# A change to a kernel

A Trainium2 kernel in raw Bass. Each change is traced through the code before it is run; then its result is given, and at the end why.

## The inputs

From the reference program:

~~~python
kernel_name = 'mk_prb_d1_jaxref_r8_c86ae5'
~~~

The reference program's inputs, by name, type and shape:

~~~text
L0_attn_x: float32 [1, 2048, 128]
L0_attn_ln1_g: float32 [128]
L0_attn_ln1_b: float32 [128]
L0_attn_qkv_w: float32 [128, 384]
L0_attn_qkv_b: float32 [384]
L0_attn_gate_w: float32 [128, 128]
L0_attn_gate_b: float32 [128]
L0_attn_out_w: float32 [128, 128]
L0_attn_out_b: float32 [128]
L0_attn_pos_bias: float32 [38, 16]
L0_attn_ln2_g: float32 [128]
L0_attn_ln2_b: float32 [128]
L0_attn_fc1_w: float32 [128, 512]
L0_attn_fc1_b: float32 [512]
L0_attn_fc2_w: float32 [512, 128]
L0_attn_fc2_b: float32 [128]
L0_ffn_router_weight: float32 [8, 128]
L0_ffn_router_bias: float32 [8]
L0_ffn_gate_up_proj: float32 [8, 128, 256]
L0_ffn_gate_up_bias: float32 [8, 256]
L0_ffn_down_proj: float32 [8, 128, 128]
L0_ffn_down_bias: float32 [8, 128]
~~~

## The kernel

This version passes the check below. Parts that the changes do not touch are left out, as marked.

~~~python
import concourse.bass as bass
from concourse import mybir
from contextlib import ExitStack
TOKENS, D = 2048, 128
TILES = TOKENS // 128
QUARTERS, QT = 4, 4
HEADS, HD = 16, 8
HG = HEADS // 4
WINDOW = 64
FF, EXPERTS, INNER = 512, 8, 128
FC = FF // 128
EPS = 1e-5
CLOSED = -1e30
FAR = (48, 64, 96, 128, 192)
NFAR = len(FAR)
LIMIT, ALPHA = 7.0, 1.702
STEPS = 32
C_G1, C_B1, C_G2, C_B2, C_BQ, C_BK, C_GU, C_F1 = 0, 1, 2, 3, 4, 5, 6, 22
N_COLS = C_F1 + FC
R_QKV, R_GATE, R_ROUTER, R_OUT, R_FC2 = 0, 384, 512, 520, 648
N_ROW = 776
def shifted_pieces(n, first_tile):
    a, back = n % 4, n // 4
    out = []
    if a < 4:
        out.append((a, 4, 0, back))
    if a:
        out.append((0, a, 4 - a, back + 1))
    return [(g0, g1, s0, b, max(0, b - first_tile)) for g0, g1, s0, b in out]
def build(nc, x, ident, anti, headmask, before, onehot, cols, row, far_bias, band, w_tok, w_qk_router,
          gate_up, down, down_bias, fc1, fc2, out_w, out):
    fp32, fp32r = mybir.dt.float32, mybir.dt.float32r
    ALU, ACT, AX = mybir.AluOpType, mybir.ActivationFunctionType, mybir.AxisListType
    qkv_dram = nc.dram_tensor("qkv_scratch", (128, 4, 3, TILES, 32), fp32, kind="Internal").ap()
    far_dram = nc.dram_tensor("far_scratch", (QUARTERS, 4, 4, 32, QT * 36), fp32, kind="Internal").ap()
    with ExitStack() as ctx:
        def sb(name, shape, dt=fp32):
            return ctx.enter_context(nc.sbuf_tensor(name, shape, dt))
        def sem(name):
            return ctx.enter_context(nc.semaphore(name))
# ... lines 41 to 58 left out
        cols_sb = sb("cols_sb", [128, N_COLS])
        up_bias1 = sb("up_bias1", [128, EXPERTS])
        row_sb = sb("row_sb", [128, N_ROW])
        far_bias_sb = sb("far_bias_sb", [128, NFAR, HG])
# ... lines 63 to 88 left out
        vbd = sb("vbd", [128, 2, 4 * QT, 32, 4])
        prob = sb("prob", [128, 2, 8, WINDOW])
        prob_t = sb("prob_t", [128, 2, 8, WINDOW])
        mnear = sb("mnear", [128, 2, 8])
# ... lines 93 to 104 left out
        mix_t = xf[:, 0, :]
        g_act = sb("g_act", [128, 2, 512])
        u_act = sb("u_act", [128, 2, 512])
        th_act = sb("th_act", [128, 2, 512])
        rank_a = th_act[:].rearrange("p b n -> p (b n)")
        rank_b = u_act[:].rearrange("p b n -> p (b n)")
        anti_raw = u_act[:, 0, 0:128]
        band_raw = u_act[:, 1, 0:HG * WINDOW].rearrange("p (h w) -> p h w", h=HG)
        hid = vbd[:, :, :, :, :].rearrange("p b s x j -> p b (s x j)").rearrange("p b (f n) -> p b f n", f=FC)
        bank = [ctx.enter_context(nc.psum_tensor(f"bank{i}", [128, 512], fp32)) for i in range(8)]
# ... lines 115 to 123 left out
        names = ("stats_done aggr_done sd_done dve_chain normed x_tr h_tr x_hi x_lo xf_done h_hi h_lo logits_ps "
                 "qk_ps qt_done kt_done tok_ps tok_done gate_pre gate_tanh gate_done split_done consts_done "
                 "zeroed pool_chain logit_sh logit_exp weights_done w_tr w_hi w_lo "
                 "w_hi2 db_done db_hi vbd_done qm_done sfar_done far_sh far_exp mfar_done score_ps near_max "
                 "shifted near_exp sum_done probt_done gate_ps up_ps wrep_ps g_raw u_raw g_half u_clip g_tanh "
                 "glu_done gu_done act_done acc_ps acc_done o_ps o_done lfar_done inv_done ofar_done o_tr mix1 "
                 "mix2 mix_done mix_tr mixt_done attn_ps x1_done bias_added base_done fc1_ps hid_done fc2_ps "
                 "y_done h2_tr h2_aff h2_hi h2_lo stats2 mall_done normed2 w3_zeroed down_ps o_pv").split()
        S = {n: sem(n) for n in names}
        SPLITS = ([(wtok_hi, wtok_lo, 0, 512), (wqk_hi, wqk_lo, 0, 264)]
                  + [(gu_hi, gu_lo, 512 * i, 512) for i in range(4)] + [(fc1_hi, fc1_lo, 0, 512)])
        SPLIT_SRC = [w_tok, w_qk_router] + [gate_up[:, 512 * i:512 * i + 512] for i in range(4)] + [fc1]
        N_GU = 3
        def flat2(t):
            ap = t[:]
            return ap.rearrange("p e n -> p (e n)") if len(t.shape) == 3 else ap
        FAR_SHIFT = (0, 2, 3, 4, 6)
        N_SMALL = 16 * 14
        N_MAT = 16 * 4
        with nc.Block() as block:
# ... lines 144 to 170 left out
                def keys48(q):
                    for j in range(4):
                        for half in range(2):
                            n, r0, rs0 = (1, 16, 0) if half else (2, 0, 16)
                            for g0, g1, s0, back, skip in shifted_pieces(n, QT * q):
                                for w in (1, 2):
                                    dst = kv48[32 * j + r0:32 * j + r0 + 16, q % 2, w - 1, :, :].rearrange(
                                        "p (g t) x -> p g t x", g=4)[:, g0:g1, skip:QT, :]
                                    src = by_g[s0:s0 + g1 - g0, rs0:rs0 + 16, j, w,
                                               QT * q - back + skip:QT * q - back + QT, :]
                                    sp.dma_start(dst, src.rearrange("g r t x -> r g t x")).then_inc(k48_in[q], 16)
# ... lines 182 to 222 left out
            def k48_total(q):
                return 16 * sum(4 * 2 * len(shifted_pieces(n, QT * q)) for n in (1, 2))
            @block.gpsimd
            def _(pool):
                P = nc.gpsimd
                chain = [0]
                def link(ins):
                    chain[0] += 1
                    ins.then_inc(S["pool_chain"], 1)
                    pool.wait_ge(S["pool_chain"], chain[0])
# ... lines 233 to 238 left out
                def split(s):
                    hi, lo, at, n = SPLITS[s]
                    raw = stage[:, s % 2, 0:n]
                    pool.wait_ge(stage_in[s % 2], 16 * (s // 2 + 1))
                    if s == 0:
                        qcols = raw[:, 0:384].rearrange("p (j w x) -> p j w x", j=4, w=3)[:, :, 0, :]
                        link(P.tensor_scalar(qcols, qcols, HD ** -0.5, None, ALU.mult))
                    if s == 1:
                        link(P.tensor_scalar(raw[:, 0:128], raw[:, 0:128], HD ** -0.5, None, ALU.mult))
                    link(P.tensor_copy(flat2(hi)[:, at:at + n], raw))
                    P.tensor_tensor(flat2(lo)[:, at:at + n], raw, flat2(hi)[:, at:at + n].bitcast(fp32),
                                    ALU.subtract).then_inc(S["split_done"], 1)
                split(0)
                split(1)
                pool.wait_ge(small_in, N_SMALL)
                P.tensor_scalar(cols_sb[:, C_BQ:C_BQ + 1], cols_sb[:, C_BQ:C_BQ + 1], HD ** -0.5, None, ALU.mult)
                qrow = row_sb[:, 0:384].rearrange("p (j w x) -> p j w x", j=4, w=3)[:, :, 0, :]
                P.tensor_scalar(qrow, qrow, HD ** -0.5, None, ALU.mult)
                P.tensor_scalar(up_bias1[:], cols_sb[:, C_GU:C_GU + 16].rearrange("p (e h) -> p e h", h=2)[:, :, 1],
                                1.0, None, ALU.add)
                P.tensor_copy(anti_sb[:], anti_raw)
# ... lines 260 to 268 left out
                def far_scores(q):
# ... lines 270 to 275 left out
                    for f, n in enumerate(FAR_SHIFT):
                        if f == 0:
                            last = P.tensor_tensor(pv, qv,
                                                   kv48[:, q % 2, 0, :, :].rearrange("p (g t) x -> p g t x", g=4),
                                                   ALU.mult)
                        else:
                            for g0, g1, s0, back, skip in shifted_pieces(n, QT * q):
# ... lines 283 to 285 left out
                                last = P.tensor_tensor(pv[:, g0:g1, skip:QT, :],
                                                       qv[:, g0:g1, skip:QT, :],
                                                       hg_kv[:, 0, s0:s0 + g1 - g0, t0 + skip:t0 + QT, :], ALU.mult)
                        link(last)
                        p8 = prod[:].rearrange("p (n d) -> p n d", d=HD)
# ... lines 291 to 312 left out
                def far_output(q):
# ... lines 314 to 322 left out
                    for f, n in enumerate(FAR_SHIFT):
                        pf = sfar[:, q % 2, f, :].rearrange("p (g n) -> p g n", g=4)
                        if f == 0:
# ... lines 326 to 328 left out
                            link(P.tensor_tensor(
                                o, sfar[:, q % 2, 0, :].rearrange("p (s h) -> p s h", h=HG).unsqueeze(3).to_broadcast(
                                    [128, 4 * QT, HG, HD]),
                                kv48[:, q % 2, 1, :, :].rearrange("p s (h d) -> p s h d", d=HD), ALU.mult))
                            continue
                        pieces = [p for p in shifted_pieces(n, QT * q) if p[4] < QT]
                        for g0, g1, s0, back, skip in pieces:
                            t0 = QT * q - back
                            last = P.tensor_tensor(
# ... lines 338 to 340 left out
                                hg_kv[:, 1, s0:s0 + g1 - g0, t0 + skip:t0 + QT, :].rearrange(
                                    "p g t (h d) -> p g (t h) d", d=HD), ALU.mult)
                        link(last)
                        for g0, g1, s0, back, skip in pieces:
# ... lines 345 to 354 left out
                P.tensor_tensor(x_sb[:], x_sb[:], row_sb[:, R_FC2:R_FC2 + D].unsqueeze(1).to_broadcast(
                    [128, TILES, D]), ALU.add).then_inc(S["bias_added"], 1)
                P.tensor_scalar(gate[:], gate[:], 0.5, 0.5, ALU.mult, ALU.add).then_inc(S["gate_done"], 1)
                far_scores(1)
                split(len(SPLITS) - 1)
# ... lines 360 to 371 left out
            def _(act):
                A = nc.scalar
                def col(c):
                    return cols_sb[:, c:c + 1]
                act.wait_ge(S["aggr_done"], 1)
                A.activation(sd[:, 0, :], mv[:, :, 1], ACT.Sqrt, bias=EPS).then_inc(S["sd_done"], 1)
                act.wait_ge(S["dve_chain"], 3)
                A.activation(sd[:, 1, :], rs[:, 1, :], ACT.Sqrt, bias=EPS).then_inc(S["sd_done"], 1)
                for q in range(QUARTERS):
                    ts = slice(512 * q, 512 * q + 512)
# ... lines 382 to 389 left out
                    act.wait_ge(S["qk_ps"], 2 * q + 1)
                    A.activation(qt[:, ts], bank[2][:], ACT.Identity, bias=col(C_BQ)).then_inc(S["qt_done"], 1)
                    act.wait_ge(S["qk_ps"], 2 * q + 2)
                    A.activation(kt[:, 32 + 512 * q:32 + 512 * q + 512], bank[3][:], ACT.Identity,
                                 bias=col(C_BK)).then_inc(S["kt_done"], 1)
                act.wait_ge(S["logit_sh"], 1)
                A.activation(logit[:], logit[:], ACT.Exp).then_inc(S["logit_exp"], 1)
                for q in range(QUARTERS):
                    act.wait_ge(S["gate_pre"], QT * q + QT)
                    t = slice(QT * q, QT * q + QT)
                    A.activation(gate[:, t, :], gate[:, t, :], ACT.Tanh, scale=0.5).then_inc(S["gate_tanh"], 1)
                act.wait_ge(small_in, N_SMALL)
                act.wait_ge(S["zeroed"], 1)
                A.copy(db3[0:8, :], db_raw[:])
                A.copy(db3[32:40, :], db_raw[:]).then_inc(S["db_hi"], 1)
                act.wait_ge(S["w3_zeroed"], 1)
                for q in range(QUARTERS):
                    ts = slice(512 * q, 512 * q + 512)
                    act.wait_ge(S["w_tr"], q + 1)
                    A.copy(w3[0:8, ts], bank[7][0:8, :])
                    A.copy(w3[64:72, ts], bank[7][0:8, :]).then_inc(S["w_hi"], 1)
                def v_blocks(q):
                    act.wait_ge(hg_in[q], 16 * 12)
                    if q >= 2:
                        act.wait_ge(S["o_pv"], 8 * (q - 1) + 4)
                    for j in range(4):
                        last = A.copy(vbd[32 * j:32 * j + 32, q % 2, :, :, j].rearrange("p (g t) x -> p g (t x)", g=4),
                                      hg_kv[32 * j:32 * j + 32, 1, :, QT * q:QT * q + QT, :].rearrange(
                                          "p g t x -> p g (t x)"))
                    last.then_inc(S["vbd_done"], 1)
                def near_out(c):
                    act.wait_ge(S["o_pv"], 4 * c + 4)
                    if c == 0:
                        act.wait_ge(qkv_out[QUARTERS - 1], 16)
                    if c >= 4 and c % 2 == 0:
                        act.wait_ge(S["o_tr"], c // 2 - 1)
                    A.copy(onear[:, (c // 2) % 2, 256 * (c % 2):256 * (c % 2) + 256], bank[2][:, 0:256]
                           ).then_inc(S["o_done"], 1)
                def far_weights(q):
                    act.wait_ge(S["far_sh"], q + 1)
                    A.activation(sfar[:, q % 2, :, :], sfar[:, q % 2, :, :], ACT.Exp).then_inc(S["far_exp"], 1)
                def mix_evac(q):
                    act.wait_ge(S["mix_tr"], q + 1)
                    A.copy(mix_t, bank[7][:]).then_inc(S["mixt_done"], 1)
                v_blocks(0)
                for i in range(STEPS):
                    e = i % EXPERTS
                    act.wait_ge(S["gate_ps"], i + 1)
                    if i >= 2:
                        act.wait_ge(S["glu_done"], i - 1)
                    A.activation(g_act[:, i % 2, :], bank[3][:], ACT.Identity,
                                 bias=col(C_GU + 2 * e)).then_inc(S["g_raw"], 1)
                    act.wait_ge(S["up_ps"], i + 1)
                    if i >= 2:
                        act.wait_ge(S["down_ps"], i - 1)
                    A.activation(u_act[:, i % 2, :], bank[4][:], ACT.Identity,
                                 bias=up_bias1[:, e:e + 1]).then_inc(S["u_raw"], 1)
                    act.wait_ge(S["shifted"], i + 1)
                    if i >= 2:
                        act.wait_ge(S["probt_done"], i - 1)
                    A.activation(prob[:, i % 2, :, :], prob[:, i % 2, :, :], ACT.Exp).then_inc(S["near_exp"], 1)
                    act.wait_ge(S["g_half"], i + 1)
                    A.activation(th_act[:, i % 2, :], g_act[:, i % 2, :], ACT.Tanh, scale=ALPHA).then_inc(S["g_tanh"], 1)
                    if i % 4 == 1 and i > 4:
                        near_out(i // 4 - 1)
                    if i % 8 == 1 and i > 8:
                        far_weights(i // 8 - 1)
                    if i % 8 == 5 and i // 8 < QUARTERS - 1:
                        v_blocks(i // 8 + 1)
                    if i % 8 == 6 and i > 8:
                        mix_evac(i // 8 - 1)
                near_out(7)
                far_weights(3)
                mix_evac(3)
                act.wait_ge(S["stats2"], 1)
                A.activation(sd[:, 0, :], mv[:, :, 1], ACT.Sqrt, bias=EPS).then_inc(S["sd_done"], 1)
                for q in range(QUARTERS):
                    act.wait_ge(S["h2_aff"], q + 1)
                    A.copy(xt_hi[:, 512 * q:512 * q + 512], xf[:, q % 2, :]).then_inc(S["h2_hi"], 1)
                    for f in range(FC):
                        act.wait_ge(S["fc1_ps"], FC * q + f + 1)
                        if q >= 2 and f == 0:
                            act.wait_ge(S["fc2_ps"], q - 1)
                        A.activation(hid[:, q % 2, f, :], bank[2 + f][:], ACT.Gelu,
                                     bias=col(C_F1 + f)).then_inc(S["hid_done"], 1)
            @block.vector
            def _(dve):
                V = nc.vector
                chain = [0]
                def link(ins):
                    chain[0] += 1
                    ins.then_inc(S["dve_chain"], 1)
                    dve.wait_ge(S["dve_chain"], chain[0])
                def col(c):
                    return cols_sb[:, c:c + 1]
                for t in range(TILES):
                    if t % QT == 0:
                        dve.wait_ge(x_in[t // QT], 16)
                    last = V.bn_stats(stats[:, t, :], x_sb[:, t, :])
                last.then_inc(S["stats_done"], 1)
                dve.wait_ge(S["stats_done"], 1)
                for t in range(TILES):
                    last = V.bn_aggr(mv[:, t, :], stats[:, t, :])
                last.then_inc(S["aggr_done"], 1)
                dve.wait_ge(S["sd_done"], 1)
                link(V.reciprocal(rs[:, 0, :], sd[:, 0, :]))
                link(V.tensor_tensor(rs[:, 1, :], mv[:, :, 1], rs[:, 0, :], ALU.mult))
                link(V.tensor_tensor(rs[:, 1, :], rs[:, 1, :], rs[:, 0, :], ALU.mult))
                for t in range(TILES):
                    last = V.tensor_scalar(xn0[:, t, :], x_sb[:, t, :], mv[:, t, 0:1], rs[:, 0, t:t + 1],
                                           ALU.subtract, ALU.mult)
                dve.wait_ge(S["sd_done"], 2)
                link(V.reciprocal(rs[:, 2, :], sd[:, 1, :]))
                link(V.tensor_tensor(rs[:, 3, :], rs[:, 2, :], rs[:, 0, :], ALU.mult))
                for t in range(TILES):
                    last = V.tensor_scalar(gate[:, t, :], x_sb[:, t, :], mv[:, t, 0:1], rs[:, 3, t:t + 1],
                                           ALU.subtract, ALU.mult)
                    if t % QT == QT - 1:
                        last.then_inc(S["normed"], 1)
                dve.wait_ge(small_in, N_SMALL)
                def operands(q):
                    ts = slice(512 * q, 512 * q + 512)
                    dve.wait_ge(S["h_tr"], q + 1)
                    if q >= 2:
                        dve.wait_ge(S["h_lo"], q - 1)
                    V.tensor_scalar(xf[:, q % 2, :], bank[1][:], col(C_G1), col(C_B1), ALU.mult, ALU.add
                                    ).then_inc(S["xf_done"], 1)
                    dve.wait_ge(S["x_hi"], q + 1)
# ... lines 518 to 544 left out
                link(V.tensor_tensor(logit[:], bank[6][:, 0:TILES * EXPERTS].rearrange("p (t e) -> p t e", e=EXPERTS),
                                     row_sb[:, R_ROUTER:R_ROUTER + EXPERTS].unsqueeze(1).to_broadcast(
                                         [128, TILES, EXPERTS]), ALU.add))
                link(V.tensor_reduce(logit_m[:, 0, :], logit[:], AX.X, ALU.max))
                V.tensor_tensor(logit[:], logit[:], logit_m[:, 0, :].unsqueeze(2).to_broadcast(
                    [128, TILES, EXPERTS]), ALU.subtract).then_inc(S["logit_sh"], 1)
# ... lines 551 to 557 left out
                link(V.tensor_tensor(equal, equal, before_sb[:].rearrange("p (a b) -> p a b", a=EXPERTS).unsqueeze(1)
                                     .to_broadcast([128, TILES, EXPERTS, EXPERTS]), ALU.mult))
                link(V.tensor_tensor(greater, e4t, e4, ALU.is_gt))
                link(V.tensor_tensor(equal, equal, greater, ALU.add))
# ... lines 562 to 566 left out
                link(V.tensor_scalar(rank, rank, 2.0, None, ALU.is_lt))
                link(V.tensor_tensor(rank, rank, logit[:].rearrange("p t e -> p (t e)"), ALU.mult))
                V.tensor_tensor(rank_a[:, 0:TILES * EXPERTS].rearrange("p (t e) -> p t e", e=EXPERTS),
                                rank.rearrange("p (t e) -> p t e", e=EXPERTS),
                                logit_m[:, 2, :].unsqueeze(2).to_broadcast([128, TILES, EXPERTS]), ALU.mult
                                ).then_inc(S["normed2"], 1)
                dve.wait_ge(S["db_hi"], 1)
# ... lines 574 to 580 left out
                def masked_q(c):
                    dve.wait_ge(S["qt_done"], c // 2 + 1)
                    if c >= 2:
                        dve.wait_ge(S["score_ps"], 4 * (c - 1))
                    for j in range(4):
                        last = V.tensor_scalar(qm[:, c % 2, j, :], qt[:, 256 * c:256 * c + 256],
                                               headmask_sb[:, j:j + 1], None, ALU.mult)
                    last.then_inc(S["qm_done"], 1)
                def far_max(q):
                    dve.wait_ge(S["sfar_done"], q + 1)
                    V.tensor_reduce(mfar[:, q % 2].rearrange("p g t h -> p (g t h)"),
                                    sfar[:, q % 2, :, :].rearrange("p f n -> p n f"), AX.X, ALU.max
                                    ).then_inc(S["mfar_done"], 1)
                def sums_and_transpose(i):
                    c, h = i // 4, i % 4
                    q, tl = c // 2, 2 * (c % 2)
                    dve.wait_ge(S["near_exp"], i + 1)
                    if i >= 2:
                        dve.wait_ge(S["o_pv"], i - 1)
                    V.tensor_reduce(lsum[:, q % 2, :, tl:tl + 2, h].rearrange("p g t -> p t g"),
                                    prob[:, i % 2].rearrange("p (t g) w -> p t g w", t=2), AX.X, ALU.add
                                    ).then_inc(S["sum_done"], 1)
                    V.transpose(prob_t[:, i % 2].rearrange("p s w -> p (s w)"),
                                prob[:, i % 2].rearrange("p s w -> p (s w)")).then_inc(S["probt_done"], 1)
                def expert_out(i):
                    dve.wait_ge(S["g_tanh"], i + 1)
                    V.scalar_tensor_tensor(out=th_act[:, i % 2, :], in0=th_act[:, i % 2, :], scalar=1.0,
                                           in1=g_act[:, i % 2, :], op0=ALU.add, op1=ALU.mult).then_inc(S["glu_done"], 1)
                    dve.wait_ge(S["glu_done"], i + 1)
                    V.tensor_tensor(u_act[:, i % 2, :], th_act[:, i % 2, :], u_act[:, i % 2, :], ALU.mult
                                    ).then_inc(S["gu_done"], 1)
                    dve.wait_ge(S["gu_done"], i + 1)
                    dve.wait_ge(S["wrep_ps"], i + 1)
                    V.tensor_tensor(u_act[:, i % 2, :], u_act[:, i % 2, :], bank[5][:], ALU.mult
                                    ).then_inc(S["act_done"], 1)
                def acc_out(q):
                    dve.wait_ge(S["down_ps"], EXPERTS * (q + 1))
                    t = slice(QT * q, QT * q + QT)
                    if q == 0:
                        dve.wait_ge(S["bias_added"], 1)
                    V.tensor_tensor(x_sb[:, t, :], x_sb[:, t, :], bank[6][:].rearrange("p (t c) -> p t c", c=D),
                                    ALU.add).then_inc(S["acc_done"], 1)
                def far_sum(q):
                    dve.wait_ge(S["far_exp"], q + 1)
                    if q >= 2:
                        dve.wait_ge(far_out[q - 2], 64)
                    dve.wait_ge(S["sum_done"], 8 * q + 8)
                    link(V.tensor_reduce(lfar[:, q % 2, :], sfar[:, q % 2, :, :].rearrange("p f n -> p n f"),
                                         AX.X, ALU.add))
                    link(V.tensor_tensor(lfar[:, q % 2, :], lfar[:, q % 2, :],
                                         lsum[:, q % 2].rearrange("p g t h -> p (g t h)"), ALU.add))
                    if q == 0:
                        dve.wait_ge(S["zeroed"], 1)
                    V.reciprocal(ofar[:, q % 2, :, 32:36], lfar[:, q % 2, :].rearrange("p (s h) -> p s h", h=HG)
                                 ).then_inc(S["inv_done"], 1)
                def mix_heads(q):
                    t = slice(QT * q, QT * q + QT)
                    dve.wait_ge(far_in[q], 16)
                    dve.wait_ge(S["o_tr"], q + 1)
                    if q >= 1:
                        dve.wait_ge(S["mix_tr"], q)
                    if q == 0:
                        dve.wait_ge(S["gate_done"], 1)
                    V.tensor_tensor(mix, bank[7][:].rearrange("p (t x j) -> p t x j", t=QT, j=4),
                                    ofar_tok[:, :, :, 0:32].rearrange("p j t x -> p t x j"), ALU.add
                                    ).then_inc(S["mix1"], 1)
                    dve.wait_ge(S["mix1"], q + 1)
                    for tt in range(QT):
                        last = V.tensor_tensor(
                            mix[:, tt].rearrange("p (h d) j -> p h d j", d=HD),
                            mix[:, tt].rearrange("p (h d) j -> p h d j", d=HD),
                            ofar_tok[:, :, tt, 32:36].rearrange("p j h -> p h j").unsqueeze(2).to_broadcast(
                                [128, HG, HD, 4]), ALU.mult)
                    last.then_inc(S["mix2"], 1)
                    dve.wait_ge(S["mix2"], q + 1)
                    V.tensor_tensor(mix.rearrange("p t x j -> p t (x j)"), mix.rearrange("p t x j -> p t (x j)"),
                                    gate[:, t, :], ALU.mult).then_inc(S["mix_done"], 1)
                def residual(q):
                    t = slice(QT * q, QT * q + QT)
                    dve.wait_ge(S["attn_ps"], q + 1)
                    V.tensor_tensor(xn0[:, t, :], xn0[:, t, :], bank[7][:].rearrange("p (t c) -> p t c", c=D),
                                    ALU.add).then_inc(S["x1_done"], 1)
                    dve.wait_ge(S["x1_done"], q + 1)
                    for tt in range(QT * q, QT * q + QT):
                        last = V.bn_stats(stats[:, tt, :], xn0[:, tt, :])
                    last.then_inc(S["stats_done"], 1)
                masked_q(0)
                far_max(0)
                for i in range(STEPS):
                    c, h = i // 4, i % 4
                    q, tl = c // 2, 2 * (c % 2)
                    dve.wait_ge(S["score_ps"], i + 1)
                    V.tensor_reduce(mnear[:, i % 2, :], bank[i % 2][:].rearrange("p (s w) -> p s w", w=WINDOW),
                                    AX.X, ALU.max).then_inc(S["near_max"], 1)
                    dve.wait_ge(S["near_max"], i + 1)
                    if i % 8 == 0:
                        dve.wait_ge(S["mfar_done"], q + 1)
                        if q >= 2:
                            dve.wait_ge(S["far_sh"], q - 1)
                    mv_ = mall[:, q % 2, :, tl:tl + 2, h].rearrange("p g t -> p t g")
                    V.tensor_tensor(mv_, mnear[:, i % 2, :].rearrange("p (t g) -> p t g", t=2),
                                    mfar[:, q % 2, :, tl:tl + 2, h].rearrange("p g t -> p t g"), ALU.max
                                    ).then_inc(S["mall_done"], 1)
                    dve.wait_ge(S["mall_done"], i + 1)
                    if i >= 2:
                        dve.wait_ge(S["near_exp"], i - 1)
                    V.tensor_tensor(prob[:, i % 2].rearrange("p (t g) w -> p t g w", t=2),
                                    bank[i % 2][:].rearrange("p (t g w) -> p t g w", t=2, w=WINDOW),
                                    mv_.unsqueeze(3).to_broadcast([128, 2, 4, WINDOW]), ALU.subtract
                                    ).then_inc(S["shifted"], 1)
                    dve.wait_ge(S["g_raw"], i + 1)
                    V.tensor_scalar(g_act[:, i % 2, :], g_act[:, i % 2, :], LIMIT, 0.5, ALU.min, ALU.mult
                                    ).then_inc(S["g_half"], 1)
                    dve.wait_ge(S["u_raw"], i + 1)
                    V.tensor_scalar(u_act[:, i % 2, :], u_act[:, i % 2, :], 1.0 - LIMIT, 1.0 + LIMIT, ALU.max, ALU.min
                                    ).then_inc(S["u_clip"], 1)
                    if i >= 1:
                        sums_and_transpose(i - 1)
                        expert_out(i - 1)
                    if h == 1 and c + 1 < 8:
                        masked_q(c + 1)
                    if i % 8 == 1 and i > 8:
                        acc_out(q - 1)
                    if i % 8 == 2 and i > 8:
                        far_sum(q - 1)
                    if i % 8 == 5 and q + 1 < QUARTERS:
                        far_max(q + 1)
                    if i % 8 == 5 and q >= 1:
                        mix_heads(q - 1)
                    if i % 8 == 7 and q >= 1:
                        residual(q - 1)
                sums_and_transpose(STEPS - 1)
                expert_out(STEPS - 1)
                acc_out(3)
                far_sum(3)
                mix_heads(3)
                residual(3)
                dve.wait_ge(S["stats_done"], 1 + QUARTERS)
                for t in range(TILES):
                    last = V.bn_aggr(mv[:, t, :], stats[:, t, :])
                last.then_inc(S["stats2"], 1)
                dve.wait_ge(S["sd_done"], 3)
                link(V.reciprocal(rs[:, 0, :], sd[:, 0, :]))
                for q in range(QUARTERS):
                    for t in range(QT * q, QT * q + QT):
                        last = V.tensor_scalar(gate[:, t, :], xn0[:, t, :], mv[:, t, 0:1], rs[:, 0, t:t + 1],
                                               ALU.subtract, ALU.mult)
                    last.then_inc(S["normed"], 1)
                def ffn_operands(q):
                    ts = slice(512 * q, 512 * q + 512)
                    dve.wait_ge(S["h2_tr"], q + 1)
                    if q >= 2:
                        dve.wait_ge(S["h2_lo"], q - 1)
                    V.tensor_scalar(xf[:, q % 2, :], bank[q % 2][:], col(C_G2), col(C_B2), ALU.mult, ALU.add
                                    ).then_inc(S["h2_aff"], 1)
                    dve.wait_ge(S["h2_hi"], q + 1)
                    V.tensor_tensor(xt_lo[:, ts], xf[:, q % 2, :], xt_hi[:, ts].bitcast(fp32), ALU.subtract
                                    ).then_inc(S["h2_lo"], 1)
                def ffn_out(q):
                    t = slice(QT * q, QT * q + QT)
                    dve.wait_ge(S["fc2_ps"], q + 1)
                    dve.wait_ge(S["base_done"], q + 1)
                    V.tensor_tensor(x_sb[:, t, :], x_sb[:, t, :], bank[6 + q % 2][:].rearrange("p (t c) -> p t c", c=D),
                                    ALU.add).then_inc(S["y_done"], 1)
                ffn_operands(0)
                for q in range(1, QUARTERS):
                    ffn_operands(q)
                    ffn_out(q - 1)
                ffn_out(3)
            @block.tensor
            def _(pe):
                E = nc.tensor
                def three(out_ap, w_hi, w_lo, m_hi, m_lo, start=True):
                    E.matmul(out_ap, w_hi, m_hi, start=start, stop=False)
                    E.matmul(out_ap, w_lo, m_hi, start=False, stop=False)
                    return E.matmul(out_ap, w_hi, m_lo, start=False, stop=True)
                def transposes(q):
                    pe.wait_ge(S["normed"], q + 1)
                    if q >= 1:
                        pe.wait_ge(S["x_lo"], q)
                        pe.wait_ge(S["xf_done"], q)
                    for tt in range(QT):
                        last = E.transpose(bank[0][:, 128 * tt:128 * tt + 128], xn0[:, QT * q + tt, :], ident_sb[:])
                    last.then_inc(S["x_tr"], 1)
                    for tt in range(QT):
                        last = E.transpose(bank[1][:, 128 * tt:128 * tt + 128], gate[:, QT * q + tt, :], ident_sb[:])
                    last.then_inc(S["h_tr"], 1)
# ... lines 768 to 799 left out
                for q in range(QUARTERS):
# ... lines 801 to 806 left out
                    last.then_inc(S["w_tr"], 1)
                def scores(i):
                    c, h = i // 4, i % 4
                    b = bank[i % 2]
                    if h == 0:
                        pe.wait_ge(S["qm_done"], c + 1)
                        pe.wait_ge(S["kt_done"], c // 2 + 1)
                    if i == 0:
                        pe.wait_ge(S["consts_done"], 1)
                        pe.wait_ge(S["x_lo"], QUARTERS)
                        pe.wait_ge(S["xf_done"], QUARTERS)
                        pe.wait_ge(S["zeroed"], 1)
                    if i >= 2:
                        pe.wait_ge(S["shifted"], i - 1)
                    n0 = 0
                    if c == 0:
                        E.matmul(b[:, 0:WINDOW], anti_sb[:], band0_hi[:, h, :], start=True, stop=False,
                                 skip_group_check=True)
                        E.matmul(b[:, 32:WINDOW], anti_sb[:], band_lo[:, h, 32:], start=False, stop=False,
                                 skip_group_check=True)
                        n0 = 1
                    n = 8 - n0
                    for k, part in enumerate((band_hi, band_lo)):
                        E.matmul(b[:, WINDOW * n0:512].rearrange("p (s w) -> p s w", w=WINDOW), anti_sb[:],
                                 part[:, h, :].unsqueeze(1).to_broadcast([128, n, WINDOW]),
                                 start=(k == 0 and n0 == 0), stop=False, skip_group_check=True)
                    for s in range(8):
                        for j in range(4):
                            last = E.matmul(b[32 * j:32 * j + 32, WINDOW * s:WINDOW * s + WINDOW],
                                            qm[32 * h:32 * h + 32, c % 2, j, 32 * s:32 * s + 32],
                                            kt[32 * h:32 * h + 32, 256 * c + 32 * s:256 * c + 32 * s + WINDOW],
                                            start=False, stop=True, skip_group_check=True,
                                            tile_position=(32 * h, 32 * j))
                    last.then_inc(S["score_ps"], 1)
                def weighted_v(i):
                    c, h = i // 4, i % 4
                    if h == 0:
                        pe.wait_ge(S["vbd_done"], c // 2 + 1)
                        if c >= 1:
                            pe.wait_ge(S["o_done"], c)
                    pe.wait_ge(S["probt_done"], i + 1)
                    if i == 0:
                        pe.wait_ge(S["qt_done"], QUARTERS)
                    for s in range(8):
                        st = 8 * c + s
                        for half in range(2):
                            kst = st - 1 + half
                            if kst < 0:
                                continue
                            slot, tile, g = (kst // 16) % 2, (kst // 4) % QT, kst % 4
                            last = E.matmul(bank[2][32 * h:32 * h + 32, 32 * s:32 * s + 32],
                                            vbd[:, slot, QT * g + tile, 8 * h:8 * h + 8, :].rearrange("p x j -> p (x j)"),
                                            prob_t[:, i % 2, s, 32 * half:32 * half + 32],
                                            start=(half == 0 or st == 0), stop=(half == 1), skip_group_check=True,
                                            tile_position=(0, 32 * h))
                    last.then_inc(S["o_pv"], 1)
                def experts_in(i):
                    q, e = i // EXPERTS, i % EXPERTS
                    ts = slice(512 * q, 512 * q + 512)
                    if i == 0:
                        pe.wait_ge(S["kt_done"], QUARTERS)
                        pe.wait_ge(S["gate_pre"], TILES)
                    if q == 0 and e % 2 == 0:
                        pe.wait_ge(S["split_done"], N_GU + e // 2)
                    for half, done, b, free in ((0, "gate_ps", 3, "g_raw"), (1, "up_ps", 4, "u_raw")):
                        if i >= 1:
                            pe.wait_ge(S[free], i)
                        ws = slice(INNER * half, INNER * half + INNER)
                        three(bank[b][:], gu_hi[:, e, ws], gu_lo[:, e, ws], xt_hi[:, ts], xt_lo[:, ts]
                              ).then_inc(S[done], 1)
                def weight_rows(i):
                    q, e = i // EXPERTS, i % EXPERTS
                    if e == 0:
                        pe.wait_ge(S["w_lo"], q + 1)
                    if i >= 1:
                        pe.wait_ge(S["act_done"], i)
                    E.matmul(bank[5][:], onehot_sb[:, e, :], w3[0:40, 512 * q:512 * q + 512], start=True, stop=True
                             ).then_inc(S["wrep_ps"], 1)
                def experts_out(i):
                    q, e = i // EXPERTS, i % EXPERTS
                    if e == 0:
                        if q == 0:
                            pe.wait_ge(S["db_done"], 1)
                            pe.wait_ge(S["logit_sh"], 1)
                        else:
                            pe.wait_ge(S["acc_done"], q)
                        for tt in range(QT):
                            t = QT * q + tt
                            E.matmul(bank[6][:, 128 * tt:128 * tt + 128], w3[:, 128 * t:128 * t + 128], db3[:],
                                     start=(tt == 0), stop=False, skip_group_check=True)
                    pe.wait_ge(S["act_done"], i + 1)
                    for tt in range(QT):
                        last = E.matmul(bank[6][:, 128 * tt:128 * tt + 128], u_act[:, i % 2, 128 * tt:128 * tt + 128],
                                        down_sb[:, e, :], start=False, stop=(e == EXPERTS - 1), skip_group_check=True)
                    last.then_inc(S["down_ps"], 1)
                def heads_to_tokens(q):
                    pe.wait_ge(S["o_done"], 2 * q + 2)
                    if q == 0:
                        pe.wait_ge(S["w_lo"], QUARTERS)
                    else:
                        pe.wait_ge(S["x1_done"], q)
                    for tt in range(QT):
                        last = E.transpose(bank[7][:, 128 * tt:128 * tt + 128],
                                           onear[:, q % 2, 128 * tt:128 * tt + 128], ident_sb[:])
                    last.then_inc(S["o_tr"], 1)
                def mix_to_channels(q):
                    pe.wait_ge(S["mix_done"], q + 1)
                    for tt in range(QT):
                        last = E.transpose(bank[7][:, 128 * tt:128 * tt + 128],
                                           mix[:, tt].rearrange("p x j -> p (x j)"), ident_sb[:])
                    last.then_inc(S["mix_tr"], 1)
                def attention_out(q):
                    if q == 0:
                        pe.wait_ge(mat_in, 32)
                    pe.wait_ge(S["mixt_done"], q + 1)
                    for tt in range(QT):
                        last = E.matmul(bank[7][:, 128 * tt:128 * tt + 128], mix_t[:, 128 * tt:128 * tt + 128],
                                        outw_sb[:], start=True, stop=True)
                    last.then_inc(S["attn_ps"], 1)
                for i in range(STEPS):
                    scores(i)
                    experts_in(i)
                    if i >= 1:
                        weighted_v(i - 1)
                        experts_out(i - 1)
                    weight_rows(i)
                    if i % 8 == 4 and i > 8:
                        heads_to_tokens(i // 8 - 1)
                    if i % 8 == 6 and i > 8:
                        mix_to_channels(i // 8 - 1)
                    if i % 8 == 7 and i > 8:
                        attention_out(i // 8 - 1)
                weighted_v(STEPS - 1)
                experts_out(STEPS - 1)
                heads_to_tokens(3)
                mix_to_channels(3)
                attention_out(3)
                def ffn_transposes(q):
                    pe.wait_ge(S["normed"], QUARTERS + q + 1)
                    if q >= 2:
                        pe.wait_ge(S["h2_aff"], q - 1)
                    for tt in range(QT):
                        last = E.transpose(bank[q % 2][:, 128 * tt:128 * tt + 128], gate[:, QT * q + tt, :], ident_sb[:])
                    last.then_inc(S["h2_tr"], 1)
                def ffn_up(q):
                    ts = slice(512 * q, 512 * q + 512)
                    pe.wait_ge(S["h2_lo"], q + 1)
                    for f in range(FC):
                        if q >= 1:
                            pe.wait_ge(S["hid_done"], FC * (q - 1) + f + 1)
                        ws = slice(128 * f, 128 * f + 128)
                        three(bank[2 + f][:], fc1_hi[:, ws], fc1_lo[:, ws], xt_hi[:, ts], xt_lo[:, ts]
                              ).then_inc(S["fc1_ps"], 1)
                def ffn_down(q):
                    pe.wait_ge(S["hid_done"], FC * q + FC)
                    if q == 0:
                        pe.wait_ge(S["acc_done"], QUARTERS)
                    if q >= 2:
                        pe.wait_ge(S["y_done"], q - 1)
                    for tt in range(QT):
                        for f in range(FC):
                            last = E.matmul(bank[6 + q % 2][:, 128 * tt:128 * tt + 128],
                                            hid[:, q % 2, f, 128 * tt:128 * tt + 128], fc2_sb[:, f, :],
                                            start=(f == 0), stop=(f == FC - 1))
                    last.then_inc(S["fc2_ps"], 1)
                pe.wait_ge(S["split_done"], len(SPLITS))
                ffn_transposes(0)
# ... lines 974 to 979 left out
def kernel(**inputs):
# ... lines 981 to 987 left out
    def by_group(w):
        return w.reshape(w.shape[:-1] + (4, 4, 8)).swapaxes(-1, -2).reshape(w.shape)
# ... lines 990 to 1004 left out
    before = (np.arange(8)[None, :] < np.arange(8)[:, None]).astype(f32).reshape(1, 64)
# ... lines 1006 to 1016 left out
    aps = [nc.dram_tensor(k, v.shape, mybir.dt.from_np(v.dtype), kind="ExternalInput").ap() for k, v in arrays.items()]
    y = nc.dram_tensor("y", (TOKENS, D), mybir.dt.float32, kind="ExternalOutput").ap()
# ... lines 1019 to 1022 left out
~~~

## The check

Each version is built for the chip and then run in the instruction-level simulator with its race detector on. The run must end, and the outputs must be finite and agree with the reference within bounds. A version can fail by a data race, a semaphore race, a deadlock, NaN or inf, wrong values, a read of memory that it has not written, or a refusal by the build. The simulator fills memory that was never written with NaN and refuses most reads of bytes that still belong to an earlier tile.

## Change 1, to the kernel above

~~~diff
--- before.py
+++ after.py
@@ -432,25 +432,27 @@
                     act.wait_ge(S["mix_tr"], q + 1)
                     A.copy(mix_t, bank[7][:]).then_inc(S["mixt_done"], 1)
                 v_blocks(0)
-                for i in range(STEPS):
-                    e = i % EXPERTS
-                    act.wait_ge(S["gate_ps"], i + 1)
-                    if i >= 2:
-                        act.wait_ge(S["glu_done"], i - 1)
-                    A.activation(g_act[:, i % 2, :], bank[3][:], ACT.Identity,
-                                 bias=col(C_GU + 2 * e)).then_inc(S["g_raw"], 1)
-                    act.wait_ge(S["up_ps"], i + 1)
-                    if i >= 2:
-                        act.wait_ge(S["down_ps"], i - 1)
-                    A.activation(u_act[:, i % 2, :], bank[4][:], ACT.Identity,
-                                 bias=up_bias1[:, e:e + 1]).then_inc(S["u_raw"], 1)
-                    act.wait_ge(S["shifted"], i + 1)
-                    if i >= 2:
-                        act.wait_ge(S["probt_done"], i - 1)
-                    A.activation(prob[:, i % 2, :, :], prob[:, i % 2, :, :], ACT.Exp).then_inc(S["near_exp"], 1)
-                    act.wait_ge(S["g_half"], i + 1)
-                    A.activation(th_act[:, i % 2, :], g_act[:, i % 2, :], ACT.Tanh, scale=ALPHA).then_inc(S["g_tanh"], 1)
-                    if i % 4 == 1 and i > 4:
+                for i in range(STEPS + 1):
+                    if i < STEPS:
+                        act.wait_ge(S["shifted"], i + 1)
+                        A.activation(prob[:, i % 2, :, :], prob[:, i % 2, :, :], ACT.Exp).then_inc(S["near_exp"], 1)
+                    if i >= 1:
+                        act.wait_ge(S["g_half"], i)
+                        A.activation(th_act[:, (i - 1) % 2, :], g_act[:, (i - 1) % 2, :], ACT.Tanh, scale=ALPHA
+                                     ).then_inc(S["g_tanh"], 1)
+                    if i < STEPS:
+                        e = i % EXPERTS
+                        act.wait_ge(S["gate_ps"], i + 1)
+                        if i >= 2:
+                            act.wait_ge(S["glu_done"], i - 1)
+                        A.activation(g_act[:, i % 2, :], bank[3][:], ACT.Identity,
+                                     bias=col(C_GU + 2 * e)).then_inc(S["g_raw"], 1)
+                        act.wait_ge(S["up_ps"], i + 1)
+                        if i >= 2:
+                            act.wait_ge(S["down_ps"], i - 1)
+                        A.activation(u_act[:, i % 2, :], bank[4][:], ACT.Identity,
+                                     bias=up_bias1[:, e:e + 1]).then_inc(S["u_raw"], 1)
+                    if i % 4 == 2 and i > 4:
                         near_out(i // 4 - 1)
                     if i % 8 == 1 and i > 8:
                         far_weights(i // 8 - 1)
@@ -664,6 +666,13 @@
                     for tt in range(QT * q, QT * q + QT):
                         last = V.bn_stats(stats[:, tt, :], xn0[:, tt, :])
                     last.then_inc(S["stats_done"], 1)
+                def clips(i):
+                    dve.wait_ge(S["g_raw"], i + 1)
+                    V.tensor_scalar(g_act[:, i % 2, :], g_act[:, i % 2, :], LIMIT, 0.5, ALU.min, ALU.mult
+                                    ).then_inc(S["g_half"], 1)
+                    dve.wait_ge(S["u_raw"], i + 1)
+                    V.tensor_scalar(u_act[:, i % 2, :], u_act[:, i % 2, :], 1.0 - LIMIT, 1.0 + LIMIT, ALU.max, ALU.min
+                                    ).then_inc(S["u_clip"], 1)
                 masked_q(0)
                 far_max(0)
                 for i in range(STEPS):
@@ -683,35 +692,32 @@
                                     ).then_inc(S["mall_done"], 1)
                     dve.wait_ge(S["mall_done"], i + 1)
                     if i >= 2:
-                        dve.wait_ge(S["near_exp"], i - 1)
+                        dve.wait_ge(S["probt_done"], i - 1)
                     V.tensor_tensor(prob[:, i % 2].rearrange("p (t g) w -> p t g w", t=2),
                                     bank[i % 2][:].rearrange("p (t g w) -> p t g w", t=2, w=WINDOW),
                                     mv_.unsqueeze(3).to_broadcast([128, 2, 4, WINDOW]), ALU.subtract
                                     ).then_inc(S["shifted"], 1)
-                    dve.wait_ge(S["g_raw"], i + 1)
-                    V.tensor_scalar(g_act[:, i % 2, :], g_act[:, i % 2, :], LIMIT, 0.5, ALU.min, ALU.mult
-                                    ).then_inc(S["g_half"], 1)
-                    dve.wait_ge(S["u_raw"], i + 1)
-                    V.tensor_scalar(u_act[:, i % 2, :], u_act[:, i % 2, :], 1.0 - LIMIT, 1.0 + LIMIT, ALU.max, ALU.min
-                                    ).then_inc(S["u_clip"], 1)
                     if i >= 1:
+                        clips(i - 1)
                         sums_and_transpose(i - 1)
                         expert_out(i - 1)
                     if h == 1 and c + 1 < 8:
                         masked_q(c + 1)
-                    if i % 8 == 1 and i > 8:
+                    if i % 8 == 2 and i > 8:
                         acc_out(q - 1)
                     if i % 8 == 2 and i > 8:
                         far_sum(q - 1)
                     if i % 8 == 5 and q + 1 < QUARTERS:
                         far_max(q + 1)
-                    if i % 8 == 5 and q >= 1:
+                    if i % 8 == 6 and q >= 1:
                         mix_heads(q - 1)
-                    if i % 8 == 7 and q >= 1:
-                        residual(q - 1)
+                    if i % 8 == 0 and q >= 2:
+                        residual(q - 2)
+                clips(STEPS - 1)
                 sums_and_transpose(STEPS - 1)
                 expert_out(STEPS - 1)
                 acc_out(3)
+                residual(2)
                 far_sum(3)
                 mix_heads(3)
                 residual(3)
@@ -923,21 +929,22 @@
                         last = E.matmul(bank[7][:, 128 * tt:128 * tt + 128], mix_t[:, 128 * tt:128 * tt + 128],
                                         outw_sb[:], start=True, stop=True)
                     last.then_inc(S["attn_ps"], 1)
-                for i in range(STEPS):
-                    scores(i)
-                    experts_in(i)
-                    if i >= 1:
-                        weighted_v(i - 1)
-                        experts_out(i - 1)
-                    weight_rows(i)
-                    if i % 8 == 4 and i > 8:
+                for i in range(STEPS + 2):
+                    if i < STEPS:
+                        scores(i)
+                    if i >= 2:
+                        weighted_v(i - 2)
+                        experts_out(i - 2)
+                    if 1 <= i <= STEPS:
+                        weight_rows(i - 1)
+                    if i < STEPS:
+                        experts_in(i)
+                    if i % 8 == 5 and i > 8:
                         heads_to_tokens(i // 8 - 1)
                     if i % 8 == 6 and i > 8:
                         mix_to_channels(i // 8 - 1)
                     if i % 8 == 7 and i > 8:
                         attention_out(i // 8 - 1)
-                weighted_v(STEPS - 1)
-                experts_out(STEPS - 1)
                 heads_to_tokens(3)
                 mix_to_channels(3)
                 attention_out(3)
~~~

### Trace

1. The diff, hunk by hunk.
 - ACT loop: `range(STEPS + 1)`. Each trip is now Exp(i) on `prob`, Tanh(i-1) into `th_act`, then the Identity evacuations of banks 3 and 4 into `g_act` and `u_act`. The Exp loses its wait on `probt_done`. `near_out` moves from `i % 4 == 1` to `i % 4 == 2`.
 - DVE, new `clips(i)`: `g_act`, `u_act`, waits on `g_raw` and `u_raw`, increments of `g_half` and `u_clip`.
 - DVE loop: the write of `prob` waits on `probt_done` instead of `near_exp`. Clips run one step late. `acc_out` moves to `i % 8 == 2`, `mix_heads` to 6, `residual` to the next trip with `i % 8 == 0`. After the loop come `clips(31)` and `residual(2)`.
 - PE loop: `range(STEPS + 2)`, in the order scores(i), weighted_v(i-2), experts_out(i-2), weight_rows(i-1), experts_in(i). `heads_to_tokens` moves to `i % 8 == 5`. Banks 0 to 7.

2. Can Exp(i) run over `prob` still being read? The DVE write of slot i%2 now has `dve.wait_ge(S["probt_done"], i - 1)`, so transpose i-2 has finished. Exp waits for `shifted` at i+1, which comes after that write. For i = 2 the wait is `probt_done` 1, from `sums_and_transpose(0)` in DVE trip 1. In trip 31 it is 30, from trip 30. The removed ACT wait is covered.

3. Does `clips(i-1)` order its neighbours? It writes `u_act` on DVE, and `expert_out(i-1)` reads `u_act` in the same trip with no wait on `u_clip`. Between them stands `dve.wait_ge(S["glu_done"], i + 1)` on the later `scalar_tensor_tensor`. The Trainium skill gives the VectorE queue as strict FIFO and warns that a read after write there needs a semaphore; this completion, of an instruction behind the clip, supplies one. `g_act` goes through `g_half`, Tanh and `g_tanh` before the glu read. Tanh(i-1) overwrites `th_act` slot (i-1)%2. Its last reader, the product of step i-3, was waited for by `gu_done` in an earlier DVE trip, before the clip that raises `g_half` to i.

4. First trips of the ACT and PE pair.
 - PE trip 0: scores(0), then experts_in(0), giving `gate_ps` 1 and `up_ps` 1.
 - ACT trip 0: Exp(0), then g(0) and u(0), raising `g_raw` and `u_raw` to 1.
 - PE trip 1: scores(1), weight_rows(0), then experts_in(1), whose waits on `g_raw` and `u_raw` at 1 are met.
 - DVE trip 1: clips(0); sums(0); expert_out(0), which needs `g_tanh` 1. ACT trip 1 gives that after Exp(1), and `shifted` 2 came earlier in the same DVE trip.
 - PE trip 2: weighted_v(0) and experts_out(0), whose `probt_done` 1 and `act_done` 1 come from DVE trip 1.
 These trips advance.

5. Does bank 2 still hand over between weighted_v and near_out? `weighted_v` at h == 0 has `if c >= 1: pe.wait_ge(S["o_done"], c)`. Index 4 is c = 1, h = 0, called in PE trip 6, and needs `o_done` 1. Only `near_out(0)` raises `o_done`, now under `i % 4 == 2 and i > 4`, so in ACT trip 6.
 - Within ACT trip 6, `near_out(0)` comes after `act.wait_ge(S["gate_ps"], i + 1)`, that is `gate_ps` 7.
 - `gate_ps` 7 is raised by experts_in(6). In PE trip 6 that call comes after weighted_v(4), experts_out(4) and weight_rows(5).
 - PE waits inside weighted_v(4) for `o_done` 1. ACT waits for `gate_ps` 7 and has not reached `near_out(0)`.

6. Can either side get round step 5? After PE trip 5, `gate_ps` is 6: experts_in(0) to experts_in(5). No other line raises it. `o_done` is 0, since ACT trip 5 has 5 % 4 == 1 and no longer calls `near_out`. The waits are sequencer waits in each queue's program order, so nothing behind them can issue. The PE's ability to pull LDWEIGHTS ahead, which the Trainium skill states, does not move a matmul past that wait. The cycle is closed on every schedule. In the old code `near_out(0)` ran in ACT trip 5, which needed only `gate_ps` 6, and experts_in stood before weighted_v.

7. Is there a second such place? `experts_out(8)` in PE trip 10 waits for `acc_done` 1. `acc_out(0)` now runs in DVE trip 10, after `expert_out(9)`, which waits for `wrep_ps` 10. That increment is weight_rows(9), in PE trip 10 after experts_out(8). PE waits for DVE and DVE for PE, so this is another cycle, met later.

8. The attention tail. `heads_to_tokens(0)` in PE trip 13 needs `o_done` 2, from near_out(1) in ACT trip 10. `mix_heads(0)` is in DVE trip 14, `mix_to_channels(0)` at the end of PE trip 14, `mix_evac(0)` in ACT trip 14 and `attention_out(0)` in PE trip 15. `residual(0)` is in DVE trip 16, ahead of `heads_to_tokens(1)` in PE trip 21. In the tail, `residual(2)` precedes `mix_heads(3)`, and `heads_to_tokens(3)` waits for `x1_done` 3. These indices close: the moved calls cover q = 0, 1, 2 once each and the tail covers the rest.

9. Could a data race be met before trip 6? Banks 0 and 1 are released to scores(i) by `shifted` i-1. Banks 3 and 4 are released by `g_raw` and `u_raw` at i. Bank 5 is released by `act_done` in weight_rows. `prob_t` is rewritten by sums(i) only after `o_pv` i-1. `u_act` is rewritten by ACT only after `down_ps` i-1, from experts_out(i-2), which now precedes experts_in(i). No operand changes memory or form, so nothing new arises for the build.

10. Weighing. The cycle of step 5 is certain and comes first, at trip 6; that of step 7 is a second certain cycle behind it. No race, wrong value or unwritten read was found ahead of them. The forecast is a hang, with PE at `o_done` 1 and ACT at `gate_ps` 7.

Verdict before the run: it deadlocks (chance of passing: 2 in 100).

### Result

The version deadlocked.

~~~text
DeadlockException: Deadlock detected!
simulate(): machine quiescent with 20 timeline(s) still parked — deadlock:
  core 0 I-1560: parked on SemWait { wait: SyncWait { sync_type: semaphore, id: 177, ant_name: Some("wrep_ps"), wait_mode: sem_ge_imm, wait_value: Some(6), wait_reg: None }, receive_overhead_ns: 7 }
  core 0 I-212: parked on SemWait { wait: SyncWait { sync_type: semaphore, id: 192, ant_name: Some("ofar_done"), wait_mode: sem_ge_imm, wait_value: Some(1), wait_reg: None }, receive_overhead_ns: 0 }
  core 0 I-2971: parked on SemWait { wait: SyncWait { sync_type: semaphore, id: 189, ant_name: Some("o_done"), wait_mode: sem_ge_imm, wait_value: Some(1), wait_reg: None }, receive_overhead_ns: 12 }
  core 0 I-500: parked on SemWait { wait: SyncWait { sync_type: semaphore, id: 212, ant_name: Some("mall_done"), wait_mode: sem_ge_imm, wait_value: Some(8), wait_reg: None }, receive_overhead_ns: 35 }
[cut]
~~~

## Trying a fix

Steps 5 and 7 hold. The message's `o_done` 1 is PE inside `weighted_v(4)`; `wrep_ps` 6 is DVE inside `expert_out(5)`, behind it. The message is cut before any `gate_ps` line. `near_out` and `acc_out` must each run one trip earlier, ahead of the loops' closing waits.

~~~diff
--- before.py
+++ after.py
@@ -453,5 +453,5 @@
                         A.activation(u_act[:, i % 2, :], bank[4][:], ACT.Identity,
                                      bias=up_bias1[:, e:e + 1]).then_inc(S["u_raw"], 1)
-                    if i % 4 == 2 and i > 4:
+                    if i % 4 == 1 and i > 4:
                         near_out(i // 4 - 1)
                     if i % 8 == 1 and i > 8:
@@ -704,5 +704,5 @@
                     if h == 1 and c + 1 < 8:
                         masked_q(c + 1)
-                    if i % 8 == 2 and i > 8:
+                    if i % 8 == 1 and i > 8:
                         acc_out(q - 1)
                     if i % 8 == 2 and i > 8:
~~~

`near_out(0)` in ACT trip 5 needs `o_pv` 4, raised before `gate_ps` 6 in PE trip 5. `acc_out(0)` in DVE trip 9 needs `down_ps` 8, raised before `wrep_ps` 9. Both therefore precede their PE consumers in trips 6 and 10. Counts stay complete: c = 0 to 6 and q = 0 to 2 in the loops. The pipelining remains. The chief risk is an order in the left-out Pool or DMA code that the later `mix_heads` and `residual` disturb. Chance of passing: 89 in 100.

The patched version passed the check.

The run confirms that both hand-overs close with `near_out` and `acc_out` back in their old trips; it was not run on a chip. It cures the fault and gives up only those two moves. Neither hunk ran alone, so the `acc_out` hunk rests on counting. `near_out(0)` also waits for `qkv_out[QUARTERS - 1]` and `acc_out(0)` for `bias_added`; what raises the first, and part of what precedes the second on Pool, is left out, so only the pass speaks for those waits. The cause's "must each run one trip earlier" is false: `near_out(0)` could stay in ACT trip 6 ahead of the `gate_ps` wait, and `acc_out(0)` in DVE trip 10 ahead of `expert_out(9)`.

## Why change 1 failed

The rule, from the code, is that an increment must not stand behind a wait that itself needs it. Before the change, `near_out(0)` in ACT trip 5 stood behind no later `gate_ps` than 6, and `experts_in` preceded `weighted_v`. The same rule covers `acc_done`, which `acc_out(0)` used to raise in DVE trip 9. A chip would hang too: the Trainium skill's page on debugging hangs names unsatisfiable semaphore waits as a cause (not run).

The trace in hindsight. Steps 5 and 6 decided it and hold. The result settles the PE side; the ACT side, `gate_ps` 7, follows from the code. Step 7's second cycle recounts correctly but was not reached in the failing run. The patched version does not have it: `if i % 8 == 1 and i > 8` puts `acc_out(0)` in DVE trip 9, where its `down_ps` 8 comes from `experts_out(7)` of PE trip 9. Step 8 rested partly on lines left out, among them those that raise `far_in`; the pass of the patched version, which keeps those calls where the change put them except `near_out(1)`, now back in ACT trip 9, bears it out.

To carry over. When a software pipeline reorders calls on one engine and shifts the trip of a hand-over on another, write out for each moved increment which waits stand before it in its own queue and whether any needs a call behind the wait it must release.
